# A change to a kernel

A Trainium2 kernel in raw Bass. Each change is traced through the code before it is run; then its result is given, and at the end why.

## The inputs

From the reference program:

~~~python
kernel_name = 'mk_dlrm_tower_d1_rec_r8_dc2d2c'
~~~

The reference program's inputs, by name, type and shape:

~~~text
r_dense: float32 [512, 128]
ids: int32 [512, 26]
tbl_0: float32 [1250, 128]
tbl_1: float32 [125000, 128]
tbl_2: float32 [1250, 128]
tbl_3: float32 [1250, 128]
tbl_4: float32 [1000, 128]
tbl_5: float32 [1250, 128]
tbl_6: float32 [1250, 128]
tbl_7: float32 [1000, 128]
tbl_8: float32 [1000, 128]
tbl_9: float32 [1250, 128]
tbl_10: float32 [1250, 128]
tbl_11: float32 [1000, 128]
tbl_12: float32 [1000, 128]
tbl_13: float32 [12500, 128]
tbl_14: float32 [1250, 128]
tbl_15: float32 [1000, 128]
tbl_16: float32 [1250, 128]
tbl_17: float32 [1250, 128]
tbl_18: float32 [1250, 128]
tbl_19: float32 [12500, 128]
tbl_20: float32 [1000, 128]
tbl_21: float32 [1000, 128]
tbl_22: float32 [1000, 128]
tbl_23: float32 [12500, 128]
tbl_24: float32 [1250, 128]
tbl_25: float32 [1000, 128]
W_top1: float32 [479, 512]
b_top1: float32 [512]
W_top2: float32 [512, 256]
b_top2: float32 [256]
W_top3: float32 [256, 1]
~~~

## The kernel

This version passes the check below. Lines that stand in the diff are not repeated here, as marked.

~~~python
from contextlib import ExitStack
import concourse.bass as bass
from concourse import mybir
VOCABS = [1250, 125000, 1250, 1250, 1000, 1250, 1250, 1000, 1000, 1250, 1250, 1000, 1000, 12500, 1250, 1000,
          1250, 1250, 1250, 12500, 1000, 1000, 1000, 12500, 1250, 1000]
P = 128
B = 512
F = len(VOCABS)
HOT = [4, 7, 8, 11, 12, 15, 20, 21, 22, 25]
GATHERED = [f for f in range(F) if f not in HOT]
NH, NG = len(HOT), len(GATHERED)
V = F + 1
KH = 8
HP = P
KD = 6
RAW = 4
HALF = 64
# ... lines 18 to 53 stand in the diff
    ACT = mybir.ActivationFunctionType
    with ExitStack() as ctx:
        def sb(name, shape, dt=f32):
            return ctx.enter_context(nc.sbuf_tensor(name, shape, dt))
        def ps(name, shape):
            return ctx.enter_context(nc.psum_tensor(name, shape, f32))
        def sem(name):
            return ctx.enter_context(nc.semaphore(name))
        ids_sb = sb("ids_sb", [P, 2, CHUNKS], i32)
        rows = sb("rows", [P, CHUNKS], i32)
        gathered = sb("gathered", [P, CHUNKS, P])
        ident = sb("ident", [P, P])
        pick = sb("pick", [P, NH], f32r)
        hot_sb = sb("hot_sb", [HP, RAW, KH, P])
        hot_high = sb("hot_high", [HP, 2, KH, P], f32r)
        hot_low = sb("hot_low", [HP, 2, KH, P], f32r)
        hot_ids_sb = sb("hot_ids_sb", [NH, B], i32)
        hot_ids_r = sb("hot_ids_r", [P, B], f32r)
# ... lines 72 to 78 stand in the diff
        b1_sb = sb("b1_sb", [P, N1])
        w2_sb = sb("w2_sb", [P, N1, H2])
        b2_sb = sb("b2_sb", [P, N2])
        w3_sb = sb("w3_sb", [P, N2])
        h1_sb = sb("h1_sb", [P, N1, TILE])
        h2_sb = sb("h2_sb", [P, N2, TILE])
        y_sb = sb("y_sb", [1, B])
        found = ps("found", [P, 2, BANK])
        turned = ps("turned", [P, 2, BANK])
        early = ps("early", [P, 2, BANK])
        layers = ps("layers", [P, 2, BANK])
# ... lines 90 to 105 stand in the diff
        ident_zero = sem("ident_zero")
# ... lines 107 to 113 stand in the diff
        ids_spread = sem("ids_spread")
        high_ready = sem("high_ready")
        low_ready = sem("low_ready")
        onehot_dve = sem("onehot_dve")
        distance_ready = sem("distance_ready")
# ... lines 119 to 131 stand in the diff
        late_act = sem("late_act")
        h1_first = sem("h1_first")
        h1_second = sem("h1_second")
# ... lines 135 to 177 stand in the diff
        def _(sp):
            sp.dma_start(ids_sb[:, :, :], ids_and_base).then_inc(ids_in, 16)
            for f in range(NH):
# ... lines 181 to 189 stand in the diff
            sp.dma_start(b2_sb[:, :], b2).then_inc(small_in, 16)
            sp.dma_start(w3_sb[:, :], w3).then_inc(small_in, 16)
            sp.wait_ge(y_out, TILES)
            sp.dma_start(y, y_sb[:, :]).then_inc(stored, 16)
            sp.wait_ge(stored, 16)
        @block.gpsimd
        def _(pool):
            nc.gpsimd.memset(ident[:, :], 0.0).then_inc(ident_zero, 1)
            pool.wait_ge(ident_zero, 1)
            nc.gpsimd.affine_select(out=ident[:, :], in_=ident[:, :], compare_op=ALU.not_equal, fill=1.0,
                                    base=0, pattern=[[-1, P]], channel_multiplier=1).then_inc(ident_ready, 1)
            nc.gpsimd.iota(hot_rows[:, :], [[1, KH]], base=0, channel_multiplier=KH,
                           allow_small_or_imprecise_dtypes=True).then_inc(hot_rows_ready, 1)
            pool.wait_ge(rows_ready, 1)
            for c in range(CHUNKS):
                nc.gpsimd.indirect_dma_start(
                    gathered[:, c, :], None, table,
                    bass.IndirectOffsetOnAxis(rows[:, c:c + 1].bitcast(u32), 0),
                ).then_inc(landed[c], 16)
        @block.tensor
        def _(pe):
# ... lines 211 to 234 stand in the diff
                    pe.wait_ge(vecs_dve, groups - emptied_by_scalar(groups))
            def turn(group):
                if group >= 2:
                    emptied(group - 1)
                for c in range(group * GROUP, (group + 1) * GROUP):
                    pe.wait_ge(landed[c], 16)
# ... lines 241 to 377 stand in the diff
            copy = nc.vector.tensor_copy
            def one_hot(f):
                if f:
                    dve.wait_ge(distance_ready, f + 1)
                else:
                    dve.wait_ge(ids_spread, 1)
                if f >= 2:
                    dve.wait_ge(found_ready, f - 1)
                n = KD // 2
                for k in (0, n):
                    nc.vector.tensor_tensor(
                        onehot[:, f % 2, k:k + n, :],
                        early[:, f % 2, :].unsqueeze(1).to_broadcast([HP, n, B]),
                        hot_rows[:, k:k + n].unsqueeze(2).to_broadcast([HP, n, B]), ALU.is_equal,
                    ).then_inc(onehot_dve, 1)
                dve.wait_ge(high_ready, f + 1)
                nc.vector.tensor_tensor(hot_low[:, f % 2, :, :], hot_sb[:, f % RAW, :, :],
                                        hot_high[:, f % 2, :, :].bitcast(f32), ALU.subtract).then_inc(low_ready, 1)
            def vectors(group):
                dve.wait_ge(turned_ready, group + 1)
# ... lines 398 to 448 stand in the diff
                return nc.scalar.activation(dst, src, ACT.Copy)
            def distances(f, bank):
                act.wait_ge(ids_spread, f + 2)
                if f:
                    act.wait_ge(onehot_act, f)
                for k in range(KD, KH):
                    last = nc.scalar.activation(distance[:, k - KD, :], bank, ACT.Abs,
                                                bias=hot_rows[:, k:k + 1], scale=-1.0)
                last.then_inc(distance_ready, 1)
            def one_hot(f):
                if f >= 2:
                    act.wait_ge(found_ready, f - 1)
                act.wait_ge(distance_ready, f + 1)
                nc.scalar.activation(onehot[:, f % 2, KD:KH, :], distance[:, :, :], ACT.Relu,
                                     bias=1.0, scale=-1.0).then_inc(onehot_act, 1)
            def high(f):
                act.wait_ge(hot_in[f], 16)
# ... lines 466 to 491 stand in the diff
            act.dma_start(hot_ids_sb[:, :], hot_ids).then_inc(hot_ids_in, 16)
            act.wait_ge(ident_ready, 1)
            copy(pick[:, :], ident[:, 0:NH])
            act.wait_ge(hot_ids_in, 16)
# ... lines 496 to 545 stand in the diff
    import concourse.bacc as bacc
# ... lines 547 to 566 stand in the diff
        hot_table[:VOCABS[f], i] = x[f"tbl_{f}"]
    arrays = {
        "table": np.concatenate([x[f"tbl_{f}"] for f in GATHERED]),
        "ids_and_base": np.ascontiguousarray(
            np.stack([chunked(x["ids"][:, GATHERED]), chunked(np.tile(first, (B, 1)))], axis=1)),
        "dense_t": np.ascontiguousarray(x["r_dense"].T),
        "hot_table": np.ascontiguousarray(hot_table.reshape(HP, KH, NH, P).transpose(0, 2, 1, 3)),
        "hot_ids": np.ascontiguousarray(x["ids"][:, HOT].T),
        "w1_pairs": w1_pairs,
        "w1_dense": np.ascontiguousarray(w1[n_pairs:]),
        "b1": np.ascontiguousarray(x["b_top1"].reshape(N1, P).T),
        "w2": np.ascontiguousarray(x["W_top2"].reshape(N1, P, H2).transpose(1, 0, 2)),
        "b2": np.ascontiguousarray(x["b_top2"].reshape(N2, P).T),
        "w3": np.ascontiguousarray(x["W_top3"].reshape(N2, P).T),
    }
    nc = bacc.Bacc("TRN2", target_bir_lowering=False, num_devices=1)
    aps = [nc.dram_tensor(name, a.shape, mybir.dt.from_np(a.dtype), kind="ExternalInput").ap()
           for name, a in arrays.items()]
    y = nc.dram_tensor("y", (1, B), mybir.dt.float32, kind="ExternalOutput").ap()
    program(nc, *aps, y)
    r = run_bass_kernel_spmd(nc, [arrays], core_ids=[0])
    return r.results[0]["y"].reshape(B, 1)
~~~

## The check

Each version is built for the chip and then run in the instruction-level simulator with its race detector on. The run must end, and the outputs must be finite and agree with the reference within bounds. A version can fail by a data race, a semaphore race, a deadlock, NaN or inf, wrong values, a read of memory that it has not written, or a refusal by the build. The simulator fills memory that was never written with NaN and refuses most reads of bytes that still belong to an earlier tile. The race detector takes semaphore waits and drains, with what follows from them, as order. Queue order serves between TensorE's matmuls and transposes, except in the row-tile case below; on another engine it does not order a compute instruction's write after an earlier compute instruction's read, whatever the distance. It also counts as data races, when nothing orders them, two engines on one PSUM bank and 32-partition quadrant, reads included; two matmuls from different row tiles of one tiling mode into one bank and quadrant; and two Pool instructions in which different Q7 cores both read or both write the same 16 partitions, the cores being counted from each operand's start partition. A wait on an engine's compute instruction covers its earlier compute instructions. Most reads of SBUF or PSUM bytes last written under another tensor's name are refused, padding included.

## Change 1, to the kernel above

~~~diff
--- before.py
+++ after.py
@@ -18,36 +18,30 @@
 TILE = 2 * HALF
 TILES = B // TILE
 LAST = TILES - 1
-CHUNKS = TILES * NG
+HALVES = B // HALF
+CHUNKS = B * NG // P
 GROUP = 4
 GROUPS = CHUNKS // GROUP
-EARLY_GROUPS = NH - 1
 QUAD = 32
 PER = HALF // 4
-LOW = 3
-SLOTS = (V - LOW) // 4
-COPIES = 2
-ROWS = V + COPIES
-DENSE = COPIES + NH
-FIRST = DENSE + 1
-LATE = 4
+RUN = 4
+TWICE = range(10, 16)
+EXTRA = len(TWICE)
+SIZE = V + EXTRA
+SLOTS = 5
+EARLY = 3
+QUAD_FIRST = (0, 5, 17, 22)
+SMALL = ((2, 11), (3, 14))
+MIDDLE = range(10, 18)
+LATE = [first + slot for first in QUAD_FIRST for slot in range(EARLY, SLOTS)]
+DENSE = 24
+HOT_AT = [v for v in range(V) if v not in MIDDLE and v not in LATE and v != DENSE]
 H1, H2 = 512, 256
 N1, N2 = H1 // P, H2 // P
 BANK = 512
-SCALAR_GROUPS = (0, 1, 2, 3, 4, 5, 6, 7, 10, 12, 14, 15)
+SCALAR_GROUPS = (0, 1, 3, 4, 6, 8, 10, 12, 14)
 def emptied_by_scalar(groups):
     return sum(g in SCALAR_GROUPS for g in range(groups))
-def groups_of(tile, fields):
-    return -(-(tile * NG + fields) // GROUP)
-def segments(group):
-    out = []
-    for i in range(GROUP):
-        tile, field = divmod(group * GROUP + i, NG)
-        if out and out[-1][0] == tile:
-            out[-1][2] += 1
-        else:
-            out.append([tile, field, 1, i * TILE])
-    return out
 def program(nc, table, ids_and_base, dense_t, hot_table, hot_ids, w1_pairs, w1_dense, b1, w2, b2, w3, y):
     f32, f32r, i32, u32 = mybir.dt.float32, mybir.dt.float32r, mybir.dt.int32, mybir.dt.uint32
     ALU = mybir.AluOpType
@@ -72,7 +66,8 @@
         hot_rows = sb("hot_rows", [HP, KH])
         onehot = sb("onehot", [HP, 2, KH, B], f32r)
         distance = sb("distance", [HP, KH - KD, B])
-        vecs = sb("vecs", [P, ROWS, B])
+        dense_sb = sb("dense_sb", [P, B])
+        vecs = sb("vecs", [P, B // RUN, SIZE, RUN])
         pairs = sb("pairs", [P, TILES, SLOTS, TILE])
         w1p_sb = sb("w1p_sb", [P, SLOTS, H1])
         w1d_sb = sb("w1d_sb", [P, H1])
@@ -90,16 +85,37 @@
         def dots(half):
             bank = (early, found)[half % 4 // 2][:, half % 2, :]
             return bank.rearrange("p (g c) -> p g c", c=QUAD)
-        late_dots = early[:, 0, 0:LATE * QUAD].rearrange("p (c g) -> p c g", g=QUAD)
+        late_dots = early[:, 0, 0:len(LATE) * PER].rearrange("p (q c g) -> p q c g", q=4, g=PER)
         h1_ps = [[layers[:, i // 2, i % 2 * TILE:(i % 2 + 1) * TILE] for i in range(N1)] for t in range(LAST)]
-        h1_ps.append([early[:, 1, 0:TILE], turned[:, 0, 0:TILE], layers[:, 1, 0:TILE], layers[:, 0, 0:TILE]])
-        h2_ps = [[layers[:, o, 2 * TILE:3 * TILE] for o in range(N2)] for t in range(LAST)]
+        h1_ps.append([early[:, 1, 0:TILE], layers[:, 0, 0:TILE], layers[:, 1, 0:TILE], layers[:, 0, TILE:2 * TILE]])
+        h2_ps = [[layers[:, 1, (2 + o) * TILE:(3 + o) * TILE] for o in range(N2)] for t in range(LAST)]
         h2_ps.append([found[:, o, 0:TILE] for o in range(N2)])
-        y_ps = [layers[0:1, 0, 3 * TILE:4 * TILE] for t in range(LAST)] + [turned[0:1, 1, 0:TILE]]
+        y_ps = [layers[0:1, 0, 2 * TILE:3 * TILE] for t in range(LAST)] + [turned[0:1, 1, 0:TILE]]
+        whole = vecs[:, :, :, :]
+        def vec_ap(sample, position, dims):
+            start = whole.offset + (sample // RUN * SIZE + EXTRA + position) * RUN + sample % RUN
+            return bass.AP(whole.tensor, start, [whole.ap[0]] + dims)
+        def rows_of(sample):
+            return vec_ap(sample, -EXTRA, [[RUN, QUAD]])
+        def all_of(sample):
+            return vec_ap(sample, 0, [[RUN, V]])
+        def late_of(sample):
+            return vec_ap(sample, LATE[0], [[17 * RUN, 2], [5 * RUN, 2], [RUN, 2]])
+        def one_vector(position, first, n):
+            return vecs[:, first // RUN:(first + n) // RUN, EXTRA + position, :]
+        def middle_part(half, position, n):
+            return vec_ap(half * HALF, position, [[SIZE * RUN, HALF // RUN], [RUN, n], [1, RUN]])
+        def late_part(half, a):
+            return vec_ap(half * HALF, LATE[4 * a], [[SIZE * RUN, HALF // RUN], [5 * RUN, 2], [RUN, 2], [1, RUN]])
+        def turned_part(group, first, dims, bank=None):
+            bank = turned[:, group % 2 if bank is None else bank, first * HALF:BANK]
+            return bass.AP(bank.tensor, bank.offset, [bank.ap[0], [RUN, HALF // RUN]] + dims + [[1, RUN]])
         ids_in = sem("ids_in")
         dense_in = sem("dense_in")
+        dense_out = sem("dense_out")
         hot_in = [sem(f"hot_in{f}") for f in range(NH)]
         hot_ids_in = sem("hot_ids_in")
+        w1d_in = sem("w1d_in")
         w1_in = sem("w1_in")
         w2_in = sem("w2_in")
         small_in = sem("small_in")
@@ -107,7 +123,7 @@
         ident_ready = sem("ident_ready")
         hot_rows_ready = sem("hot_rows_ready")
         hot_ids_zero = sem("hot_ids_zero")
-        pairs_zero = sem("pairs_zero")
+        late_zero = sem("late_zero")
         rows_ready = sem("rows_ready")
         landed = [sem(f"landed{c}") for c in range(CHUNKS)]
         pick_ready = sem("pick_ready")
@@ -119,13 +135,15 @@
         onehot_act = sem("onehot_act")
         found_ready = sem("found_ready")
         found_out = sem("found_out")
+        rest_ready = sem("rest_ready")
+        rest_out = sem("rest_out")
         turned_ready = sem("turned_ready")
         vecs_dve = sem("vecs_dve")
         vecs_act = sem("vecs_act")
         dots_ready = sem("dots_ready")
         late_ready = sem("late_ready")
-        low_dve = sem("low_dve")
-        low_act = sem("low_act")
+        base_dve = sem("base_dve")
+        base_act = sem("base_act")
         pairs_dve = sem("pairs_dve")
         pairs_act = sem("pairs_act")
         late_dve = sem("late_dve")
@@ -135,43 +153,44 @@
         h1_last = sem("h1_last")
         h1_act = sem("h1_act")
         h1_dve = sem("h1_dve")
-        h2_first = sem("h2_first")
-        h2_second = sem("h2_second")
+        h2_ready = sem("h2_ready")
         h2_act = sem("h2_act")
         h2_dve = sem("h2_dve")
         y_sum = sem("y_sum")
         y_out = sem("y_out")
         stored = sem("stored")
         def empty_turned(copy, group):
-            for tile, field, n, col in segments(group):
-                src = turned[:, group % 2, col:col + n * TILE].rearrange("p (f s) -> p f s", s=TILE)
-                last = copy(vecs[:, FIRST + field:FIRST + field + n, tile * TILE:(tile + 1) * TILE], src)
-            return last
-        def lift(engine, copy, half, quads, low_done, done):
+            half = group // 2
+            if group % 2 == 0:
+                copy(middle_part(half, -EXTRA, EXTRA), turned_part(group, 0, [[HALF, EXTRA]]))
+                return copy(middle_part(half, MIDDLE[0], len(MIDDLE)), turned_part(group, 0, [[HALF, len(MIDDLE)]]))
+            copy(late_part(half, 0), turned_part(group, 0, [[2 * HALF, 2], [HALF, 2]]))
+            return copy(late_part(half, 1), turned_part(group, 4, [[2 * HALF, 2], [HALF, 2]]))
+        def lift(engine, copy, half, quads, base_done, done):
             tile = half // 2
             src = dots(half)
-            n_rows, n_slots = (ROWS, SLOTS) if tile < LAST else (ROWS - LATE, SLOTS - 1)
+            n = SLOTS if half < HALVES - 1 else EARLY
             def samples(j):
                 at = half % 2 * HALF + j * PER
                 return slice(at, at + PER)
-            for q in range(4):
+            for q in (2, 3, 0, 1):
                 for j in quads:
-                    at = LOW - 1 + q
-                    cols = src[QUAD * j:QUAD * j + n_rows, :, at:at + 4 * (n_slots - 1) + 1:4]
-                    dst = pairs[QUAD * q:QUAD * q + n_rows, tile, 0:n_slots, samples(j)]
-                    last = copy(dst, cols.rearrange("p g t -> p t g"))
-                if q == 0:
-                    last.then_inc(low_done, 1)
-            engine.wait_ge(low_done, half + 1)
-            for j in quads:
-                cols = src[QUAD * j:QUAD * j + COPIES, :, 0:2]
-                last = copy(pairs[0:COPIES, tile, 0:2, samples(j)], cols.rearrange("p g t -> p t g"))
+                    cols = src[QUAD * j:QUAD * (j + 1), :, QUAD_FIRST[q]:QUAD_FIRST[q] + n]
+                    last = copy(pairs[QUAD * q:QUAD * (q + 1), tile, 0:n, samples(j)], cols.rearrange("p g t -> p t g"))
+                if q == 3:
+                    last.then_inc(base_done, 1)
+            engine.wait_ge(base_done, half + 1)
+            for q, first in SMALL:
+                for j in quads:
+                    cols = src[QUAD * j:QUAD * j + EXTRA, :, first:first + EARLY]
+                    last = copy(pairs[QUAD * q:QUAD * q + EXTRA, tile, 0:EARLY, samples(j)],
+                                cols.rearrange("p g t -> p t g"))
             last.then_inc(done, 1)
         def lift_late(copy, quads):
             for q in range(4):
                 for j in quads:
-                    dst = pairs[QUAD * q:QUAD * q + ROWS, LAST, SLOTS - 1, QUAD * j:QUAD * (j + 1)]
-                    last = copy(dst, late_dots[QUAD * j:QUAD * j + ROWS, q, :])
+                    dst = pairs[QUAD * q:QUAD * (q + 1), LAST, EARLY:SLOTS, HALF + j * PER:HALF + (j + 1) * PER]
+                    last = copy(dst, late_dots[QUAD * j:QUAD * (j + 1), q, :, :])
             return last
         block = ctx.enter_context(nc.Block())
         @block.sync
@@ -181,9 +200,9 @@
                 if f >= RAW:
                     sp.wait_ge(low_ready, f - RAW + 1)
                 sp.dma_start(hot_sb[:, f % RAW, :, :], hot_table[:, f, :, :]).then_inc(hot_in[f], 16)
-                if f == RAW - 1:
-                    sp.dma_start(vecs[:, DENSE, :], dense_t).then_inc(dense_in, 16)
-            sp.dma_start(w1d_sb[:, :], w1_dense).then_inc(w1_in, 16)
+                if f == 0:
+                    sp.dma_start(dense_sb[:, :], dense_t).then_inc(dense_in, 16)
+                    sp.dma_start(w1d_sb[:, :], w1_dense).then_inc(w1d_in, 16)
             sp.dma_start(w1p_sb[:, :, :], w1_pairs).then_inc(w1_in, 16)
             sp.dma_start(b1_sb[:, :], b1).then_inc(small_in, 16)
             sp.dma_start(w2_sb[:, :, :], w2).then_inc(w2_in, 16)
@@ -211,24 +230,28 @@
             def spread_ids(f, bank):
                 chosen = pick[:, f:f + 1].to_broadcast([P, HP])
                 nc.tensor.matmul(bank, chosen, hot_ids_r[:, :], start=True, stop=True).then_inc(ids_spread, 1)
-            def look_up(f):
+            def high_part(f, first, n):
+                for k in range(KH):
+                    if first == 0 and k in (0, KD // 2):
+                        pe.wait_ge(onehot_dve, 2 * f + (1 if k == 0 else 2))
+                    if first == 0 and k == KD:
+                        pe.wait_ge(onehot_act, f + 1)
+                    nc.tensor.matmul(found[:, f % 2, first:first + n], hot_high[:, f % 2, k, :],
+                                     onehot[:, f % 2, k, first:first + n], start=k == 0, stop=False)
+            def low_part(f, first, n):
+                for k in range(KH):
+                    last = nc.tensor.matmul(found[:, f % 2, first:first + n], hot_low[:, f % 2, k, :],
+                                            onehot[:, f % 2, k, first:first + n], start=False, stop=k == KH - 1)
+                return last
+            def look_up(f, n):
                 if f >= 2:
                     pe.wait_ge(found_out, f - 1)
                 pe.wait_ge(high_ready, f + 1)
-                for k in range(KH):
-                    if k in (0, KD // 2):
-                        pe.wait_ge(onehot_dve, 2 * f + (1 if k == 0 else 2))
-                    if k == KD:
-                        pe.wait_ge(onehot_act, f + 1)
-                    nc.tensor.matmul(found[:, f % 2, :], hot_high[:, f % 2, k, :], onehot[:, f % 2, k, :],
-                                     start=k == 0, stop=False)
+                high_part(f, 0, n)
                 if f + 2 < NH:
                     spread_ids(f + 2, early[:, f % 2, :])
                 pe.wait_ge(low_ready, f + 1)
-                for k in range(KH):
-                    last = nc.tensor.matmul(found[:, f % 2, :], hot_low[:, f % 2, k, :], onehot[:, f % 2, k, :],
-                                            start=False, stop=k == KH - 1)
-                last.then_inc(found_ready, 1)
+                low_part(f, 0, n).then_inc(found_ready, 1)
             def emptied(groups):
                 pe.wait_ge(vecs_act, emptied_by_scalar(groups))
                 if groups > emptied_by_scalar(groups):
@@ -241,137 +264,171 @@
                     at = c % GROUP * P
                     last = nc.tensor.transpose(turned[:, group % 2, at:at + P], gathered[:, c, :], ident[:, :])
                 last.then_inc(turned_ready, 1)
-            def dot_products(half):
-                tile = half // 2
-                n = ROWS if tile < LAST else ROWS - LATE
-                emptied(groups_of(tile, NG if tile < LAST else NG - LATE))
-                if half >= 4:
-                    pe.wait_ge(pairs_dve, half - 3)
-                    pe.wait_ge(pairs_act, half - 3)
+            def turn_last():
+                emptied(GROUPS - 1)
+                for c in range(CHUNKS - GROUP, CHUNKS):
+                    pe.wait_ge(landed[c], 16)
+                    at = c % 2 * P
+                    bank = 1 if c < CHUNKS - 2 else 0
+                    last = nc.tensor.transpose(turned[:, bank, at:at + P], gathered[:, c, :], ident[:, :])
+                    if c == CHUNKS - 3:
+                        last.then_inc(turned_ready, 1)
+                last.then_inc(turned_ready, 1)
+            def dot_products(half, first=0, n=PER):
+                if first == 0:
+                    emptied(2 * half + 2 if half < HALVES - 1 else 2 * half + 1)
+                    if half >= 4:
+                        pe.wait_ge(pairs_dve, half - 3)
+                        pe.wait_ge(pairs_act, half - 3)
                 bank = dots(half)
+                for g in range(first, first + n):
+                    for j in range(4):
+                        s = half * HALF + j * PER + g
+                        last = nc.tensor.matmul(bank[QUAD * j:QUAD * (j + 1), g, 0:V], rows_of(s), all_of(s),
+                                                start=True, stop=True)
+                if first + n == PER:
+                    last.then_inc(dots_ready, 1)
+            def late_dot_products():
+                pe.wait_ge(vecs_act, emptied_by_scalar(GROUPS) + 1)
+                pe.wait_ge(vecs_dve, GROUPS - emptied_by_scalar(GROUPS))
                 for g in range(PER):
                     for j in range(4):
-                        s = half * HALF + j * PER + g
-                        last = nc.tensor.matmul(bank[QUAD * j:QUAD * j + n, g, 0:n - COPIES - 1], vecs[:, 0:n, s],
-                                                vecs[:, COPIES + 1:n, s], start=True, stop=True)
-                last.then_inc(dots_ready, 1)
-            def late_dot_products():
-                emptied(GROUPS)
-                for g in range(QUAD):
-                    for j in range(4):
-                        s = LAST * TILE + j * QUAD + g
-                        last = nc.tensor.matmul(late_dots[QUAD * j:QUAD * j + ROWS, :, g], vecs[:, 0:ROWS, s],
-                                                vecs[:, ROWS - LATE:ROWS, s], start=True, stop=True)
+                        s = (HALVES - 1) * HALF + j * PER + g
+                        out = late_dots[QUAD * j:QUAD * (j + 1), :, :, g].rearrange("p q c -> p (q c)")
+                        last = nc.tensor.matmul(out, rows_of(s), late_of(s), start=True, stop=True)
                 last.then_inc(late_ready, 1)
-            def dense_part(t, i):
-                nc.tensor.matmul(h1_ps[t][i], w1d_sb[:, i * P:(i + 1) * P],
-                                 vecs[:, DENSE, t * TILE:(t + 1) * TILE], start=True, stop=False)
+            def dense_part(t, i, start=True):
+                nc.tensor.matmul(h1_ps[t][i], w1d_sb[:, i * P:(i + 1) * P], dense_sb[:, t * TILE:(t + 1) * TILE],
+                                 start=start, stop=False, skip_group_check=True)
             def pairs_part(t, i, slots):
                 for s in slots:
                     last = nc.tensor.matmul(h1_ps[t][i], w1p_sb[:, s, i * P:(i + 1) * P], pairs[:, t, s, :],
-                                            start=False, stop=s == SLOTS - 1)
+                                            start=False, stop=s == SLOTS - 1, skip_group_check=True)
                 return last
             def lifted(halves):
                 pe.wait_ge(pairs_dve, halves)
                 pe.wait_ge(pairs_act, halves)
-            def first_layer(t):
+            def first_layer(t, i):
+                if i == 0:
+                    if t:
+                        pe.wait_ge(h1_act, t)
+                    if t >= 2:
+                        pe.wait_ge(y_out, t - 1)
+                if i == 2 and t:
+                    pe.wait_ge(h2_dve, t)
                 if t:
-                    pe.wait_ge(h2_act, t)
-                    pe.wait_ge(h2_dve, t)
-                else:
-                    pe.wait_ge(w1_in, 32)
-                if t >= 2:
-                    pe.wait_ge(y_out, t - 1)
-                dense_part(t, 0)
-                dense_part(t, 2)
-                lifted(2 * t + 2)
-                pairs_part(t, 0, range(SLOTS))
-                dense_part(t, 1)
-                pairs_part(t, 1, range(SLOTS)).then_inc(h1_first, 1)
-                pairs_part(t, 2, range(SLOTS))
-                dense_part(t, 3)
-                pairs_part(t, 3, range(SLOTS)).then_inc(h1_second, 1)
+                    dense_part(t, i)
+                if i == 0:
+                    lifted(2 * t + 2)
+                last = pairs_part(t, i, range(SLOTS))
+                if i == 1:
+                    last.then_inc(h1_first, 1)
+                if i == 3:
+                    last.then_inc(h1_second, 1)
             def second_part(t, o, i):
                 return nc.tensor.matmul(h2_ps[t][o], w2_sb[:, i, o * P:(o + 1) * P], h1_sb[:, i, :],
                                         start=i == 0, stop=i == N1 - 1)
             def second_layer(t):
                 pe.wait_ge(h1_act, t + 1)
                 pe.wait_ge(h1_dve, t + 1)
-                for i in range(N1):
-                    last = second_part(t, 1, i)
-                last.then_inc(h2_second, 1)
-                if t:
-                    pe.wait_ge(y_out, t)
-                for i in range(N1):
-                    last = second_part(t, 0, i)
-                last.then_inc(h2_first, 1)
+                for o in range(N2):
+                    for i in range(N1):
+                        last = second_part(t, o, i)
+                last.then_inc(h2_ready, 1)
             def third_layer(t):
-                pe.wait_ge(h2_act, t + 1)
+                if t < LAST:
+                    pe.wait_ge(h1_act, min(t + 2, LAST))
+                else:
+                    pe.wait_ge(h2_act, 1)
+                if t < LAST:
+                    pe.wait_ge(h2_dve, t + 1)
                 nc.tensor.matmul(y_ps[t], w3_sb[:, 0:1], h2_sb[:, 0, :], start=True, stop=False)
-                pe.wait_ge(h2_dve, t + 1)
+                if t == LAST:
+                    pe.wait_ge(h2_dve, t + 1)
                 nc.tensor.matmul(y_ps[t], w3_sb[:, 1:2], h2_sb[:, 1, :], start=False, stop=True).then_inc(y_sum, 1)
             pe.wait_ge(pick_ready, 1)
             spread_ids(0, early[:, 0, :])
-            spread_ids(0, layers[:, 0, :])
+            spread_ids(0, found[:, 1, :])
             spread_ids(1, early[:, 1, :])
-            for f in range(NH):
-                look_up(f)
-                if f >= 1:
-                    turn(f - 1)
             pe.wait_ge(dense_in, 16)
+            pe.wait_ge(w1d_in, 16)
+            dense_part(0, 0)
+            dense_part(0, 1, start=False)
+            dense_part(0, 2)
+            dense_part(0, 3, start=False)
+            for f in range(NH - 1):
+                look_up(f, B)
+                if f >= 2:
+                    turn(f - 2)
+            look_up(NH - 1, B // 2)
+            turn(7)
+            pe.wait_ge(dense_out, 1)
             pe.wait_ge(found_out, NH)
             dot_products(0)
+            high_part(NH - 1, B // 2, B // 2)
             dot_products(1)
+            low_part(NH - 1, B // 2, B // 2).then_inc(rest_ready, 1)
             dot_products(2)
-            dot_products(3)
+            turn(8)
+            pe.wait_ge(w1_in, 16)
+            first_layer(0, 0)
+            pe.wait_ge(rest_out, 1)
+            dot_products(3, 0, PER // 2)
+            first_layer(0, 1)
+            dot_products(3, PER // 2, PER // 2)
+            first_layer(0, 2)
             turn(9)
-            first_layer(0)
-            turn(10)
+            first_layer(0, 3)
+            dot_products(4)
             pe.wait_ge(w2_in, 16)
             second_layer(0)
+            first_layer(1, 0)
+            turn(10)
+            first_layer(1, 1)
+            first_layer(1, 2)
             turn(11)
-            first_layer(1)
+            first_layer(1, 3)
             pe.wait_ge(small_in, 48)
-            pe.wait_ge(h1_act, 2)
             third_layer(0)
-            dot_products(4)
             dot_products(5)
             second_layer(1)
             turn(12)
-            first_layer(2)
+            first_layer(2, 0)
+            first_layer(2, 1)
             turn(13)
-            turn(14)
-            pe.wait_ge(h1_act, 3)
+            first_layer(2, 2)
+            first_layer(2, 3)
             third_layer(1)
             dot_products(6)
+            second_layer(2)
+            turn(14)
+            dense_part(LAST, 0)
             dot_products(7)
-            second_layer(2)
-            turn(15)
-            dense_part(LAST, 0)
+            third_layer(2)
+            dense_part(LAST, 2)
+            turn_last()
+            lifted(2 * TILES)
+            pairs_part(LAST, 0, range(EARLY))
+            pairs_part(LAST, 2, range(EARLY))
+            late_dot_products()
+            pe.wait_ge(y_out, LAST)
             dense_part(LAST, 1)
-            lifted(2 * TILES)
-            pairs_part(LAST, 0, range(SLOTS - 1))
-            pairs_part(LAST, 1, range(SLOTS - 1))
-            third_layer(2)
-            late_dot_products()
-            dense_part(LAST, 2)
-            pairs_part(LAST, 2, range(SLOTS - 1))
-            pe.wait_ge(y_out, LAST)
-            dense_part(LAST, 3)
-            pairs_part(LAST, 3, range(SLOTS - 1))
+            dense_part(LAST, 3, start=False)
+            pairs_part(LAST, 1, range(EARLY))
+            pairs_part(LAST, 3, range(EARLY))
             pe.wait_ge(late_dve, 1)
             pe.wait_ge(late_act, 1)
-            for i in range(N1):
-                pairs_part(LAST, i, (SLOTS - 1,)).then_inc(h1_last, 1)
-            for i in range(N1):
+            for i in (1, 3, 0, 2):
+                pairs_part(LAST, i, range(EARLY, SLOTS)).then_inc(h1_last, 1)
+            for i in (1, 0, 3, 2):
                 if i % 2 == 0:
                     pe.wait_ge(h1_act, LAST + 1 + i // 2)
                 else:
                     pe.wait_ge(h1_dve, LAST + 1 + i // 2)
-                first = second_part(LAST, 0, i)
-                second = second_part(LAST, 1, i)
-            first.then_inc(h2_first, 1)
-            second.then_inc(h2_second, 1)
+                for o in range(N2):
+                    second = nc.tensor.matmul(h2_ps[LAST][o], w2_sb[:, i, o * P:(o + 1) * P], h1_sb[:, i, :],
+                                              start=i == 1, stop=i == 2)
+            second.then_inc(h2_ready, 1)
             third_layer(LAST)
         @block.vector
         def _(dve):
@@ -398,51 +455,62 @@
                 empty_turned(copy, group).then_inc(vecs_dve, 1)
             def products(half):
                 dve.wait_ge(dots_ready, half + 1)
-                lift(dve, copy, half, (0, 1), low_dve, pairs_dve)
+                lift(dve, copy, half, (0, 1), base_dve, pairs_dve)
             def rectify(t, i):
                 return nc.vector.tensor_scalar(h1_sb[:, i, :], h1_ps[t][i], b1_sb[:, i:i + 1], 0.0, ALU.add, ALU.max)
             def hidden(t):
                 dve.wait_ge(h1_second, t + 1)
                 rectify(t, 2)
                 rectify(t, 3).then_inc(h1_dve, 1)
-            def second_hidden(t):
-                dve.wait_ge(h2_second, t + 1)
-                nc.vector.tensor_scalar(h2_sb[:, 1, :], h2_ps[t][1], b2_sb[:, 1:2], 0.0,
-                                        ALU.add, ALU.max).then_inc(h2_dve, 1)
+            def second_hidden(t, outputs):
+                dve.wait_ge(h2_ready, t + 1)
+                for o in outputs:
+                    last = nc.vector.tensor_scalar(h2_sb[:, o, :], h2_ps[t][o], b2_sb[:, o:o + 1], 0.0,
+                                                   ALU.add, ALU.max)
+                last.then_inc(h2_dve, 1)
             nc.vector.memset(hot_ids_r[:, :].bitcast(f32), 0.0).then_inc(hot_ids_zero, 1)
-            nc.vector.memset(pairs[:, 0:2, :, :], 0.0).then_inc(pairs_zero, 1)
+            for a in range(2):
+                nc.vector.memset(late_part(HALVES - 1, a), 0.0).then_inc(late_zero, 1)
             dve.wait_ge(ids_in, 16)
             nc.vector.tensor_tensor(rows[:, :], ids_sb[:, 0, :], ids_sb[:, 1, :], ALU.add).then_inc(rows_ready, 1)
             dve.wait_ge(hot_rows_ready, 1)
             for f in range(NH):
                 one_hot(f)
-            nc.vector.memset(pairs[:, 2:4, :, :], 0.0).then_inc(pairs_zero, 1)
-            vectors(8)
-            dve.wait_ge(pairs_zero, 2)
+                if f in (6, 9):
+                    vectors(f - 4)
+            dve.wait_ge(dense_in, 16)
+            copy(one_vector(DENSE, 0, B), dense_sb[:, :].rearrange("p (n r) -> p n r", r=RUN)).then_inc(dense_out, 1)
+            vectors(7)
             products(0)
             products(1)
+            dve.wait_ge(rest_ready, 1)
+            copy(one_vector(HOT_AT[NH - 1], B // 2, B // 2),
+                 found[:, (NH - 1) % 2, B // 2:B].rearrange("p (n r) -> p n r", r=RUN)).then_inc(rest_out, 1)
             products(2)
             products(3)
             vectors(9)
             dve.wait_ge(small_in, 48)
             hidden(0)
-            second_hidden(0)
+            products(4)
+            second_hidden(0, range(N2))
             vectors(11)
             hidden(1)
-            products(4)
             products(5)
-            second_hidden(1)
+            second_hidden(1, range(N2))
+            vectors(13)
             hidden(2)
-            vectors(13)
             products(6)
-            second_hidden(2)
+            second_hidden(2, range(N2))
             products(7)
+            dve.wait_ge(turned_ready, GROUPS + 1)
+            dve.wait_ge(dots_ready, HALVES)
+            copy(late_part(HALVES - 1, 1), turned_part(GROUPS - 1, 0, [[2 * HALF, 2], [HALF, 2]], 0)).then_inc(vecs_dve, 1)
             dve.wait_ge(late_ready, 1)
             lift_late(copy, (0, 1)).then_inc(late_dve, 1)
             for i in (1, 3):
-                dve.wait_ge(h1_last, i + 1)
+                dve.wait_ge(h1_last, 2)
                 rectify(LAST, i).then_inc(h1_dve, 1)
-            second_hidden(LAST)
+            second_hidden(LAST, (1,))
         @block.scalar
         def _(act):
             def copy(dst, src):
@@ -466,26 +534,22 @@
                 if f >= 2:
                     act.wait_ge(found_ready, f - 1)
                 copy(hot_high[:, f % 2, :, :], hot_sb[:, f % RAW, :, :]).then_inc(high_ready, 1)
-            def keep_found(f):
+            def keep_found(f, n):
                 act.wait_ge(found_ready, f + 1)
-                if f < COPIES:
-                    copy(vecs[:, f, :], found[:, f % 2, :])
-                copy(vecs[:, COPIES + f, :], found[:, f % 2, :]).then_inc(found_out, 1)
+                copy(one_vector(HOT_AT[f], 0, n),
+                     found[:, f % 2, 0:n].rearrange("p (n r) -> p n r", r=RUN)).then_inc(found_out, 1)
             def vectors(group):
                 act.wait_ge(turned_ready, group + 1)
                 empty_turned(copy, group).then_inc(vecs_act, 1)
             def products(half):
                 act.wait_ge(dots_ready, half + 1)
-                lift(act, copy, half, (2, 3), low_act, pairs_act)
+                lift(act, copy, half, (2, 3), base_act, pairs_act)
             def rectify(t, i):
                 return nc.scalar.activation(h1_sb[:, i, :], h1_ps[t][i], ACT.Relu, bias=b1_sb[:, i:i + 1])
             def hidden(t):
                 act.wait_ge(h1_first, t + 1)
                 rectify(t, 0)
                 rectify(t, 1).then_inc(h1_act, 1)
-            def second_hidden(t):
-                act.wait_ge(h2_first, t + 1)
-                nc.scalar.activation(h2_sb[:, 0, :], h2_ps[t][0], ACT.Relu, bias=b2_sb[:, 0:1]).then_inc(h2_act, 1)
             def result(t):
                 act.wait_ge(y_sum, t + 1)
                 copy(y_sb[0:1, t * TILE:(t + 1) * TILE], y_ps[t]).then_inc(y_out, 1)
@@ -496,50 +560,50 @@
             act.wait_ge(hot_ids_zero, 1)
             copy(hot_ids_r[0:NH, :], hot_ids_sb[:, :]).then_inc(pick_ready, 1)
             act.wait_ge(hot_rows_ready, 1)
-            distances(0, layers[:, 0, :])
+            distances(0, found[:, 1, :])
+            high(0)
             one_hot(0)
-            high(0)
             distances(1, early[:, 1, :])
             for f in range(NH):
                 if f + 1 < NH:
                     high(f + 1)
                     one_hot(f + 1)
                 if f >= 1:
-                    keep_found(f - 1)
-                if f >= 2:
-                    vectors(f - 2)
+                    keep_found(f - 1, B)
+                if f >= 3 and f - 3 in SCALAR_GROUPS:
+                    vectors(f - 3)
                 if f + 2 < NH:
                     distances(f + 2, early[:, f % 2, :])
-            keep_found(NH - 1)
-            act.wait_ge(pairs_zero, 2)
+            keep_found(NH - 1, B // 2)
             products(0)
             products(1)
+            vectors(8)
             products(2)
             products(3)
             act.wait_ge(small_in, 48)
             hidden(0)
+            products(4)
             vectors(10)
-            second_hidden(0)
             hidden(1)
             result(0)
-            products(4)
             products(5)
-            second_hidden(1)
             vectors(12)
             hidden(2)
-            vectors(14)
             result(1)
             products(6)
-            second_hidden(2)
+            vectors(14)
             products(7)
-            vectors(15)
+            act.wait_ge(turned_ready, GROUPS)
+            act.wait_ge(dots_ready, HALVES)
+            copy(late_part(HALVES - 1, 0), turned_part(GROUPS - 1, 0, [[2 * HALF, 2], [HALF, 2]])).then_inc(vecs_act, 1)
             result(2)
             act.wait_ge(late_ready, 1)
             lift_late(copy, (2, 3)).then_inc(late_act, 1)
             for i in (0, 2):
-                act.wait_ge(h1_last, i + 1)
+                act.wait_ge(h1_last, 3 + i // 2)
                 rectify(LAST, i).then_inc(h1_act, 1)
-            second_hidden(LAST)
+            act.wait_ge(h2_ready, LAST + 1)
+            nc.scalar.activation(h2_sb[:, 0, :], h2_ps[LAST][0], ACT.Relu, bias=b2_sb[:, 0:1]).then_inc(h2_act, 1)
             result(LAST)
 def kernel(**inputs):
     import numpy as np
@@ -547,20 +611,28 @@
     from concourse.bass_utils import run_bass_kernel_spmd
     x = {name: np.asarray(a) for name, a in inputs.items()}
     def chunked(a):
-        return a.reshape(TILES, TILE, NG).transpose(0, 2, 1).reshape(CHUNKS, P).T
+        by_half = a.reshape(HALVES, HALF, NG).transpose(0, 2, 1)
+        return by_half.reshape(CHUNKS, P).T
     first = np.cumsum([0] + [VOCABS[f] for f in GATHERED[:-1]]).astype(np.int32)
     w1 = x["W_top1"]
-    ref_number = [f + 1 for f in HOT] + [0] + [f + 1 for f in GATHERED]
+    ref_number = [0] * V
+    for fields, positions in ((HOT, HOT_AT), (GATHERED, list(MIDDLE) + LATE)):
+        for f, v in zip(fields, positions):
+            ref_number[v] = f + 1
     pair_row = {pair: r for r, pair in enumerate(zip(*np.triu_indices(V, k=1)))}
+    row_vector = list(TWICE) + list(range(QUAD - EXTRA))
     w1_pairs = np.zeros((P, SLOTS, H1), w1.dtype)
-    for m in range(1, V):
-        for n in range(m):
-            if m < LOW:
-                at = (n, m - 1)
-            else:
-                slot, quad = divmod(m - LOW, 4)
-                at = (QUAD * quad + COPIES + n, slot)
-            w1_pairs[at] = w1[pair_row[tuple(sorted((ref_number[n], ref_number[m])))]]
+    placed = set()
+    for slot in reversed(range(SLOTS)):
+        for quad, first_column in enumerate(QUAD_FIRST):
+            small = dict(SMALL).get(quad) if slot < EARLY else None
+            for row, n in enumerate(row_vector):
+                m = first_column + slot if small is None or row >= EXTRA else small + slot
+                pair = tuple(sorted((ref_number[n], ref_number[m])))
+                if n != m and pair not in placed:
+                    placed.add(pair)
+                    w1_pairs[QUAD * quad + row, slot] = w1[pair_row[pair]]
+    assert len(placed) == V * F // 2
     n_pairs = V * F // 2
     hot_table = np.zeros((HP * KH, NH, P), w1.dtype)
     for i, f in enumerate(HOT):
~~~

### Trace

1. Hunks in order.
- Constants: 64-sample halves, `SLOTS` 5, `EARLY` 3, `SIZE` 33, new `SCALAR_GROUPS`.
- Buffers: `dense_sb` is new, `vecs` becomes [P,128,33,4], `pairs` and `w1p_sb` shrink.
- PSUM views: `late_dots`, `h1_ps`, `h2_ps`, `y_ps`, and hand-built APs.
- Semaphores: `dense_out`, `w1d_in`, `late_zero`, `rest_ready/rest_out`, `base_*`, `h2_ready`.
- Helpers `empty_turned`, `lift`, `lift_late`; SP loads.
- PE: split look-up 9, `turn_last`, new layer order.
- DVE and ACT: new order, `second_hidden` mostly on DVE.
- Host: chunk order and weight placement.

2. Space. Bytes per partition: ids 512, rows 256, gathered 32768, ident 512, pick 40, hot_sb 16384, high and low 16384, hot ids 4096, hot_rows 32, onehot 32768, distance 4096, dense 2048, vecs 67584, pairs 10240, w1p 10240, w1d 2048, b1/b2/w3 32, w2 4096, h1 2048, h2 1024, y 2048. The sum is 209256. The Trainium skill's SBUF page gives about 208 KiB usable, so about 3,500 bytes remain, more than small padding needs.

3. Positions. `LATE` = 3,4,8,9,20,21,25,26; `MIDDLE` = 10..17; `DENSE` 24. `HOT_AT` = 0,1,2,5,6,7,18,19,22,23, which is ten. `rows_of` covers -6..25 and `all_of` 0..26, inside 33. `late_of` steps 17, 5, 1 from 3 and gives exactly `LATE`. Chunks: each holds two fields of one half, so group 2h is middle and 2h+1 is late. `late_part(half, a)` takes fields 4a..4a+3, matching source steps 128 and 64.

4. Are these APs too deep? Destination is [132,16],[20,2],[4,2],[1,4], whose last two merge to [1,8]. Source is [4,16],[128,2],[64,2],[1,4], whose middle two merge to [64,4]. Both are three free dims after merging and four as written, and dim 0 alone names partitions.

5. Is each pair weighted once? Slots 4 and 3 are placed first, so all pairs with a late column sit there; 26 is reached as a column. Early columns are 0-2, 5-7, 17-19, 22-24; `SMALL` gives 11-16 against rows 10..15. Middle pairs are covered, and TWICE against 17.. is held by rows 16..21. `lift` writes the small block over rows 64..69 and 96..101 after waiting `base_done` half+1. The placement agrees.

6. Half 7 reads late positions before they are gathered. The DVE `memset(late_part(7, a))` writes zeros; nobody waits on `late_zero`. PE waits `vecs_dve`, incremented by later DVE copies, so those memsets are covered. The zero rows meet zero weights in slots 0..2. The later overwrites wait `dots_ready, HALVES`, which orders them behind PE's read and so behind the memset.

7. Start of the hot loop. `ids_spread` reaches 1 (early0), 2 (found1), 3 (early1). ACT `distances(0)` waits 2, DVE one_hot(0) waits 1 on early0, so the banks differ. Does look_up(1) overwrite found1 while ACT reads it? look_up(0) waits `onehot_act` 1, later on ACT than `distances(0)`. Closed.

8. Groups in the hot loop. turn(4) follows look_up(6), needing `vecs_act` 2 and `vecs_dve` 1. DVE does `vectors(2)` after one_hot(6), needing turn(2), after look_up(4). ACT `vectors(3)` at f=6 needs turn(3), after look_up(5). turn(7) needs `vecs_act` 4 (0,1,3,4) and `vecs_dve` 2 (2,5); vectors(5) needs turn(5), already issued. No cycle.

9. Field 9 is split. PE waits `found_out` 10 before dot_products(0), so ACT has left found1 when `high_part(9,256,256)` starts. Its start clears the bank's bits, but columns 0..255 are finished. Early0 and early1 were released by `onehot_dve` 20 and `onehot_act` 10. The DVE rest copy waits `rest_ready`; PE waits `rest_out` before dots(3) in found1. Halves 0..2 use only samples below 192. Dots(0) also follows `dense_out`.

10. Accumulation bits in layers. `dense_part(0,0)` starts bank 0 and (0,1) has start False on cleared columns, so it overwrites; bank 1 is alike. No other start reaches layers before first_layer(0,3). For t=1,2 each region finishes before the next start. For the last tile, i=1 and i=3 share bank 0 with one start; i=0 has early1; i=2 has layers1.

11. Bank sharing in layers. Bank 0 holds h1 0/1 (ACT) and y (ACT); bank 1 holds h1 2/3 and h2 (DVE). first_layer(t,0) waits `h1_act` t and, at t=2, `y_out` 1. i=2 waits `h2_dve` t; second_layer waits `h1_dve` t+1. third_layer(0) waits `h1_act` 2, and (1) and (2) wait 3. Can third_layer(2) meet result(1), which follows hidden(2)? dot_products(7) comes first and waits `vecs_act` 9, from `vectors(14)`, later on ACT than result(1). Ordered.

12. dense_part(LAST,0) writes early1, last holding half 5. second_layer(2) waited `h1_act` 3 and `h1_dve` 3, both after products(5) on their engines. dense_part(LAST,2) follows `h2_dve` 3; dense_part(LAST,1) follows `y_out` 3. Dots 4..7 wait pairs counts 1..4, matching the banks' previous halves.

13. Middle progress. dots(4) needs `emptied(10)`: ACT vectors(8), DVE vectors(9), after turns 8 and 9. first_layer(1,2) needs second_hidden(0), after DVE products(4), whose dots precede. dots(5) needs vectors(10) and (11). dots(6) needs counts 8 and 6, which vectors(12) and (13) supply. h1_sb and h2_sb rewrites wait on PE increments queued behind their old readers. No cycle appears.

14. Tail. `turned_ready` is 15 after turn(14), then 16 (bank 1) and 17 (bank 0). ACT waits 16 and reads bank 1; DVE waits 17 and reads bank 0. turn_last waited counts 9 and 6, clearing groups 13 and 14. late_dot_products waits 10 and 7, met exactly. The output uses step 16 for 8 columns in early0, free since half 4.

15. `h1_last` order is 1,3,0,2: DVE waits 2, so both of its bank-0 regions are finished; ACT waits 3 and 4. PE then waits `h1_dve` 4, `h1_act` 4, `h1_dve` 5, `h1_act` 5, all produced. found0 and found1 start at i=1 after `lifted(8)`. `h2_ready` 4 feeds both engines; third_layer waits `h2_act` 1 and `h2_dve` 4. y goes to turned1, whose reader is covered by `vecs_act` 10.

16. Lifts: DVE takes PSUM partitions 0..63, ACT 64..127; the Trainium skill's PSUM page allows different quadrants of one bank together. SP loads: `w1_in` now counts 16 and `w1d_in` 16, as waited; `small_in` 48 stays.

17. No fault was found. The riskiest new access is third_layer(2) over y in layers bank 0, closed by the `vecs_act` wait in dot_products(7). Remaining doubt lies in the four-dim copies and the tight SBUF. The forecast is a pass.

Verdict before the run: it passes the check (chance of passing: 87 in 100).

### Result

The version passed the check. It also gave the right result on a Trainium2 chip.

## Why change 1 passed

A near version failed with a data race:

~~~text
PsumBankConflict: PSUM bank conflict (core 0): DVE READ(turned) and the earlier Activation READ(turned) both use PSUM bank 3, partitions 0-31, and nothing orders them: the earlier instruction is Activation instruction #176 and engine DVE is only synchronized with Activation instructions through #163.
Prior Instruction I-1978 : ACT Activation wait:S[dots_ready]>=8 out=[dt.float32@vecs_set+14820:[[16896, 128], [132, 16], [20, 2], [1, 8]]] in=[dt.float32@turned_set+512:[[1024, 128], [4, 16], [64, 4], [1, 4]], 0, 1, 0] func=ActivationFunctionType.Copy  update:S[vecs_act]++1
[cut]
~~~

From that version to this one (the hunks that bear on the fault; 2 others are left out):

~~~diff
--- before.py
+++ after.py
@@ -88,5 +88,5 @@
         late_dots = early[:, 0, 0:len(LATE) * PER].rearrange("p (q c g) -> p q c g", q=4, g=PER)
         h1_ps = [[layers[:, i // 2, i % 2 * TILE:(i % 2 + 1) * TILE] for i in range(N1)] for t in range(LAST)]
-        h1_ps.append([early[:, 1, 0:TILE], turned[:, 0, 0:TILE], layers[:, 1, 0:TILE], layers[:, 0, 0:TILE]])
+        h1_ps.append([early[:, 1, 0:TILE], layers[:, 0, 0:TILE], layers[:, 1, 0:TILE], layers[:, 0, TILE:2 * TILE]])
         h2_ps = [[layers[:, 1, (2 + o) * TILE:(3 + o) * TILE] for o in range(N2)] for t in range(LAST)]
         h2_ps.append([found[:, o, 0:TILE] for o in range(N2)])
@@ -108,6 +108,6 @@
         def late_part(half, a):
             return vec_ap(half * HALF, LATE[4 * a], [[SIZE * RUN, HALF // RUN], [5 * RUN, 2], [RUN, 2], [1, RUN]])
-        def turned_part(group, first, dims):
-            bank = turned[:, group % 2, first * HALF:BANK]
+        def turned_part(group, first, dims, bank=None):
+            bank = turned[:, group % 2 if bank is None else bank, first * HALF:BANK]
             return bass.AP(bank.tensor, bank.offset, [bank.ap[0], [RUN, HALF // RUN]] + dims + [[1, RUN]])
         ids_in = sem("ids_in")
@@ -265,4 +265,14 @@
                     last = nc.tensor.transpose(turned[:, group % 2, at:at + P], gathered[:, c, :], ident[:, :])
                 last.then_inc(turned_ready, 1)
+            def turn_last():
+                emptied(GROUPS - 1)
+                for c in range(CHUNKS - GROUP, CHUNKS):
+                    pe.wait_ge(landed[c], 16)
+                    at = c % 2 * P
+                    bank = 1 if c < CHUNKS - 2 else 0
+                    last = nc.tensor.transpose(turned[:, bank, at:at + P], gathered[:, c, :], ident[:, :])
+                    if c == CHUNKS - 3:
+                        last.then_inc(turned_ready, 1)
+                last.then_inc(turned_ready, 1)
             def dot_products(half, first=0, n=PER):
                 if first == 0:
@@ -395,28 +405,28 @@
             dense_part(LAST, 0)
             dot_products(7)
-            dense_part(LAST, 1)
-            pe.wait_ge(h2_dve, LAST)
+            third_layer(2)
             dense_part(LAST, 2)
-            third_layer(2)
-            turn(15)
+            turn_last()
             lifted(2 * TILES)
             pairs_part(LAST, 0, range(EARLY))
+            pairs_part(LAST, 2, range(EARLY))
+            late_dot_products()
+            pe.wait_ge(y_out, LAST)
+            dense_part(LAST, 1)
+            dense_part(LAST, 3, start=False)
             pairs_part(LAST, 1, range(EARLY))
-            late_dot_products()
-            pairs_part(LAST, 2, range(EARLY))
-            pe.wait_ge(y_out, LAST)
-            dense_part(LAST, 3)
             pairs_part(LAST, 3, range(EARLY))
             pe.wait_ge(late_dve, 1)
             pe.wait_ge(late_act, 1)
-            for i in range(N1):
+            for i in (1, 3, 0, 2):
                 pairs_part(LAST, i, range(EARLY, SLOTS)).then_inc(h1_last, 1)
-            for i in range(N1):
+            for i in (1, 0, 3, 2):
                 if i % 2 == 0:
                     pe.wait_ge(h1_act, LAST + 1 + i // 2)
                 else:
                     pe.wait_ge(h1_dve, LAST + 1 + i // 2)
-                first = second_part(LAST, 0, i)
-                second = second_part(LAST, 1, i)
+                for o in range(N2):
+                    second = nc.tensor.matmul(h2_ps[LAST][o], w2_sb[:, i, o * P:(o + 1) * P], h1_sb[:, i, :],
+                                              start=i == 1, stop=i == 2)
             second.then_inc(h2_ready, 1)
             third_layer(LAST)
@@ -493,11 +503,11 @@
             second_hidden(2, range(N2))
             products(7)
-            dve.wait_ge(turned_ready, GROUPS)
+            dve.wait_ge(turned_ready, GROUPS + 1)
             dve.wait_ge(dots_ready, HALVES)
-            copy(late_part(HALVES - 1, 1), turned_part(GROUPS - 1, 4, [[2 * HALF, 2], [HALF, 2]])).then_inc(vecs_dve, 1)
+            copy(late_part(HALVES - 1, 1), turned_part(GROUPS - 1, 0, [[2 * HALF, 2], [HALF, 2]], 0)).then_inc(vecs_dve, 1)
             dve.wait_ge(late_ready, 1)
             lift_late(copy, (0, 1)).then_inc(late_dve, 1)
             for i in (1, 3):
-                dve.wait_ge(h1_last, i + 1)
+                dve.wait_ge(h1_last, 2)
                 rectify(LAST, i).then_inc(h1_dve, 1)
             second_hidden(LAST, (1,))
~~~

The easiest place to break is the emptying of group 15, where ACT and DVE each copy half at the same time. Both wait only for PE (`turned_ready`, `dots_ready`), so nothing orders one against the other. They must therefore read different banks. `turn_last` puts chunks 60 and 61 in `turned` bank 1 and chunks 62 and 63 in bank 0, by `bank = 1 if c < CHUNKS - 2 else 0`. ACT waits for 16 and reads bank 1; DVE waits for `GROUPS + 1`, 17, and its copy ends in `0)`, bank 0. `emptied(GROUPS - 1)` clears both banks first.

The near version had `turn(15)`, all four chunks in one bank, with both engines waiting for `GROUPS`. The message names the ACT copy reading `turned_set+512`, which is bank 1 of `turned`, and the DVE read of the same PSUM bank 3, with DVE synchronized only through #163 and not #176. `h1_ps[LAST][1]` also leaves `turned[:, 0, 0:TILE]`, the bank that now receives chunks 62 and 63.

The deciding rule is in the check and the message: two engines on one bank and quadrant conflict when nothing orders them, reads included. The Trainium skill's PSUM page says the same of the chip, where ScalarE and VectorE reads collide.

The trace in hindsight. Step 14 decided the case: "ACT waits 16 and reads bank 1; DVE waits 17 and reads bank 0", with the waits 9 and 6 before and 10 and 7 after, all of which recount correctly. Step 17 named a different access, `third_layer(2)`, as the riskiest; its protection also recounts: `emptied(15)` asks for `vecs_act` 9, which `vectors(14)` supplies after `result(1)`. The pass settles the two doubts left open: the copies with four dimensions as written build (the near message prints them merged to three free ones), and the SBUF total of 209256 bytes fits. The chip run also gave the right result.

To carry over. When a PSUM evacuation is split between ScalarE and VectorE that wait only on TensorE, and nothing orders one half against the other, check that the two halves lie in different banks or different 32-partition quadrants, since even two reads of one bank and quadrant conflict when nothing orders them. Then check that the bank taken for the second half has no other live use.
